# A change to a kernel

A Trainium2 kernel in raw Bass. Each change is traced through the code before it is run; then its result is given, and at the end why.

## The inputs

The reference program's inputs, by name, type and shape:

~~~text
dense_ctx: float32 [1024, 16]
ids: int32 [1024, 32]
tbl_0: float32 [1000, 16]
tbl_1: float32 [1250, 16]
tbl_2: float32 [1000, 16]
tbl_3: float32 [125000, 16]
tbl_4: float32 [1250, 16]
tbl_5: float32 [125000, 16]
tbl_6: float32 [1000, 16]
tbl_7: float32 [1250, 16]
tbl_8: float32 [1250, 16]
tbl_9: float32 [125000, 16]
tbl_10: float32 [12500, 16]
tbl_11: float32 [12500, 16]
tbl_12: float32 [125000, 16]
tbl_13: float32 [1250, 16]
tbl_14: float32 [125000, 16]
tbl_15: float32 [125000, 16]
tbl_16: float32 [12500, 16]
tbl_17: float32 [1250, 16]
tbl_18: float32 [1000, 16]
tbl_19: float32 [12500, 16]
tbl_20: float32 [12500, 16]
tbl_21: float32 [1250, 16]
tbl_22: float32 [1000, 16]
tbl_23: float32 [1250, 16]
tbl_24: float32 [1000, 16]
tbl_25: float32 [1250, 16]
tbl_26: float32 [1000, 16]
tbl_27: float32 [1250, 16]
tbl_28: float32 [12500, 16]
tbl_29: float32 [1250, 16]
tbl_30: float32 [1000, 16]
tbl_31: float32 [1250, 16]
W_top1: float32 [208, 512]
b_top1: float32 [512]
W_top2: float32 [512, 256]
b_top2: float32 [256]
W_top3: float32 [256, 1]
L0_rec_W0: float32 [32, 32, 64]
L0_rec_W1: float32 [32, 64, 64]
L0_rec_W2: float32 [32, 64, 64]
~~~

## The kernel

This version passes the check below.

~~~python
from contextlib import ExitStack
import numpy as np
import concourse.bass as bass
from concourse import mybir
F32 = mybir.dt.float32
I32 = mybir.dt.int32
BF16 = mybir.dt.bfloat16
ALU = mybir.AluOpType
ACT = mybir.ActivationFunctionType
AX_X = mybir.AxisListType.X
B, M, D = 1024, 32, 16
H = 64
P = 128
NT = B // P
SIDES, BLOCKS, ROWS = 2, 2, 32
COLS = ROWS * D
WIDE = BLOCKS * COLS
TILES = M * H // P
TILES0 = 16 * M // P
F1, F2 = 512, 256
NCTX = 16
PARTS = 3
K3 = H + NCTX
A, Bs = 0, 1
QUADS, Q = 4, 32
SLOTS = M // QUADS
TURNS = 2
V, W, X = range(3)
ROTATIONS = np.array([[1, 2, 3, 4], [6, 9, 11, 14], [12, 13, 15, 16]])
GROUPS = 16
PER_GROUP = P // GROUPS
X_ROWS = M + M // 2
PITCH = B * D + 1088
E_SHIFT = (2, 3)
LAYER0 = ((0, 0, 0), (1, 0, 1), (2, 1, 2), (3, 1, 1))
X0_GROUPS = 3
WRAP = SLOTS
PHASES = [(0, 0, A), (0, 1, A), (0, 0, Bs), (0, 2, A), (0, 1, Bs)]
for _i in range(NT):
    PHASES += [(_i, 2, A)] if _i > 0 else []
    PHASES += [(_i + 1, 0, A)] if _i + 1 < NT else []
    PHASES += [(_i, 2, Bs)]
    if _i + 1 < NT:
        PHASES += [(_i + 1, 0, Bs), (_i + 1, 1, A), (_i + 1, 1, Bs)]
NUMBER = {ph: n for n, ph in enumerate(PHASES)}
def pool_share(i, layer, side):
    if layer == 0:
        return 0
    if i == 0:
        return 4
    if i == NT - 1 or (i == NT - 2 and layer == 2):
        return 5
    if i == 1:
        return 4
    return {(1, A): 4, (1, Bs): 4, (2, A): 3, (2, Bs): 2}[layer, side]
POOL_AT = {0: (), 2: (5, 10), 3: (4, 8, 11), 4: (3, 6, 9, 11), 5: (2, 4, 6, 8, 10)}
LATE_AT = (5, 7, 9, 11)
def tile_of(turn, slot):
    return turn * SLOTS + slot % 2 * (SLOTS // 2) + slot // 2
def steps_of(i, layer, side):
    if layer == 0:
        return [("dve", tile, bank, sb) for tile, bank, sb in LAYER0]
    share = pool_share(i, layer, side)
    dve = [("dve", tile_of(turn, s), turn, s) for turn in range(TURNS)
           for s in range(SLOTS - share if turn == 0 else SLOTS)]
    pool = [("pool", tile_of(0, s), 0, s) for s in range(SLOTS - share, SLOTS)]
    out = []
    for k, step in enumerate(dve):
        at = POOL_AT[share] if (i, layer) != (0, 1) or side else LATE_AT
        while pool and at[share - len(pool)] == k:
            out.append(pool.pop(0))
        out.append(step)
    return out
STEPS = [steps_of(*ph) for ph in PHASES]
STEP_ENDS = np.cumsum([len(s) for s in STEPS]).tolist()
DVE_STEPS = [(n, k) for n, s in enumerate(STEPS) for k, step in enumerate(s) if step[0] == "dve"]
POOL_STEPS = [(n, k) for n, s in enumerate(STEPS) for k, step in enumerate(s) if step[0] == "pool"]
DVE_COUNT = {nk: c + 1 for c, nk in enumerate(DVE_STEPS)}
POOL_COUNT = {nk: c + 1 for c, nk in enumerate(POOL_STEPS)}
def step_count(n, k):
    return STEP_ENDS[n] - len(STEPS[n]) + k + 1
def last_use(n, bank):
    return max(DVE_COUNT[n, k] for k, step in enumerate(STEPS[n]) if step[0] == "dve" and step[2] == bank)
def slot_users(i, side, slot, who, count):
    return max([count[n, k] for layer in (1, 2) for n in [NUMBER[i, layer, side]]
                for k, step in enumerate(STEPS[n]) if step[0] == who and step[3] == slot], default=0)
RING, POOL_RING, ACCS, OUTS = 6, 4, 3, 2
AT_ONCE = 8
IN_PHASE = {(0, 1, A): 2, (0, 2, A): 5, (0, 1, Bs): 5, (0, 2, Bs): 6, (1, 1, A): 6,
            (1, 1, Bs): 6, (1, 2, A): 6, (1, 2, Bs): 6, (2, 1, A): 7, (2, 1, Bs): 7}
EARLY = 20
def later_gathers():
    queue = [(j, m) for j in range(2, NT) for m in range(M)]
    out = {None: queue[:AT_ONCE]}
    at = AT_ONCE
    for i, layer, side in PHASES:
        count = {0: 0, 1: (M - EARLY) // 2, 2: EARLY // 2}[layer]
        count = IN_PHASE.get((i, layer, side), 0 if i == 0 else count)
        out[i, layer, side] = queue[at:at + count]
        at += count
    return out
LATER = later_gathers()
SUM_ROWS = [(layer, side) for layer in range(3) for side in range(SIDES)]
LAST_IN3 = Bs * BLOCKS * ROWS
SUMS = {}
for _n, _ph in enumerate(PHASES[:-1]):
    SUMS.setdefault(next(m for m in range(_n + 1, len(PHASES)) if PHASES[m][1]), []).append(_ph)
def sums_after(n, k):
    at = {1: (8,), 2: (7, 9)}[len(SUMS[n])] if n in SUMS else ()
    return [SUMS[n][at.index(k)]] if k in at else []
SUMMED = [ph for n in sorted(SUMS) for ph in SUMS[n]] + [PHASES[-1]]
H1_AT, H2_AT, Y_AT = (1, Bs, 12), (2, A, 6), (2, A, 13)
PICKED = (((1, 4, 7),), ((0, 2), (6, 24)), ((8,), (13, 17)), ((21, 23, 25),), ((27, 29, 31),), ((18, 22, 26, 30),))
PICKS = [(i, g) for i in range(2) for g in range(len(PICKED))]
LINES, PER_LINE = 125, (8, 10)
MOST = max(PER_LINE)
WHOLE = 1.5 * 2 ** 23
SPREADS, HOTS = 4, 3
PICKED_FIRST = 3
ALL_PICKED = sorted(m for group in PICKED for run in group for m in run)
GATHERED = [[m for m in range(M) if i > 1 or m not in ALL_PICKED] for i in range(NT)]
LAST_ROWS = 21
FIRST_GATHERS = [[m for m in GATHERED[0] if m < X_ROWS - M], [m for m in GATHERED[0] if m >= LAST_ROWS],
                 [m for m in GATHERED[0] if X_ROWS - M <= m < LAST_ROWS]]
FIRST_SAVES = 4
LOADED_BY_ACT = (1, 4, 0, 2, 8, 13, 21, 25, 27, 31)
N_TOP_LOADS = 6
SELECTED = ((0, 0, A),)
def build(nc, ids, ctx_t, tables, sel, ident, w0a, w0b, w0d, w1, w2, wt1, bt1, wt2, bt2, wt3, out):
    with ExitStack() as stack:
        def sb(name, shape, dt=F32):
            return stack.enter_context(nc.sbuf_tensor(name, shape, dt))
        def sem(name):
            return stack.enter_context(nc.semaphore(name))
        w0_sb = sb("w0_sb", [P, TILES0, H])
        w0d_sb = sb("w0d_sb", [P, H])
        w1_sb = sb("w1_sb", [P, TILES, H])
        w2_sb = sb("w2_sb", [P, TILES, H])
        wt1_sb = sb("wt1_sb", [P, 2, F1])
        wt2_sb = sb("wt2_sb", [P, F1 // P, F2])
        wt3_sb = sb("wt3_sb", [P, F2 // P])
        bt1_sb = sb("bt1_sb", [P, F1 // P])
        bt2_sb = sb("bt2_sb", [P, F2 // P])
        idx = sb("idx", [P, NT, M], I32)
        emb = sb("emb", [P, 2, M, D])
        x0rep = sb("x0rep", [P, X0_GROUPS, SLOTS, WIDE])
        lay = sb("lay", [P, SIDES, len(E_SHIFT), WIDE])
        squares = sb("squares", [P, SIDES, WIDE])
        xk_copy = sb("xk_copy", [P, SIDES, WIDE])
        z = sb("z", [P, RING, WIDE])
        z_pool = sb("z_pool", [P, POOL_RING, WIDE])
        quotient = sb("quotient", [P, len(PER_LINE), M])
        line = sb("line", [P, 2, len(PER_LINE), M], BF16)
        rest = sb("rest", [P, 2, len(PER_LINE), M])
        count_p = sb("count_p", [P, 1])
        count_j = sb("count_j", [P, MOST])
        ident_f = sb("ident_f", [P, P])
        ident_b = sb("ident_b", [P, P], BF16)
        mask = sb("mask", [P, 2, 4 * MOST])
        select = sb("select", [P, len(E_SHIFT), P])
        layer_out = sb("layer_out", [P, OUTS, COLS])
        row_sums = sb("row_sums", [P, 2, len(SUM_ROWS), ROWS])
        in12 = sb("in12", [P, P])
        in3 = sb("in3", [K3, P])
        h1 = sb("h1", [P, F1 // P, P])
        h2 = sb("h2", [P, F2 // P, P])
        y_sb = sb("y_sb", [P, 1])
        y_last = sb("y_last", [1, P])
        flat = x0rep[:, X0_GROUPS - 1].rearrange("p s c -> p (s c)")
        lines_end = len(ALL_PICKED) * MOST * D
        lines = flat[0:LINES, 0:lines_end].rearrange("p (t c) -> p t c", c=MOST * D)
        hots_end = lines_end + HOTS * COLS
        hots = flat[0:LINES, lines_end:hots_end].rearrange("p (k c) -> p k c", c=COLS)
        chosen = flat[:, hots_end:hots_end + 2 * COLS].rearrange("p (k c) -> p k c", c=COLS)
        def per_line(m):
            return tables[m].shape[0] // LINES
        def of_group(g):
            group = [m for run in PICKED[g] for m in run]
            n = per_line(group[0])
            return group, len(group), n, PER_LINE.index(n)
        w0a_sb, w0b_sb = [z[:, n, 0:TILES0 * H].rearrange("p (t k) -> p t k", t=TILES0) for n in range(2)]
        xk = stack.enter_context(nc.psum_tensor("xk", [P, TURNS, WIDE], F32))
        acc = stack.enter_context(nc.psum_tensor("acc", [P, ACCS, COLS], F32))
        top = stack.enter_context(nc.psum_tensor("top", [P, COLS], F32))
        def spread_bank(q):
            k = q % SPREADS
            return xk[:, k // 2, k % 2 * COLS:(k % 2 + 1) * COLS]
        w0ab_in = sem("w0ab_in")
        w0_summed = sem("w0_summed")
        w0_twice_in = sem("w0_twice_in")
        w1_wrap_in = sem("w1_wrap_in")
        w2_wrap_in = sem("w2_wrap_in")
        w0_in = sem("w0_in")
        w1_in = sem("w1_in")
        w2_in = sem("w2_in")
        top_in = sem("top_in")
        idx_first_in = sem("idx_first_in")
        idx_in = sem("idx_in")
        gathered_first = [sem(f"gathered_first{g}") for g in range(len(FIRST_GATHERS))]
        gathered = [sem(f"gathered{e}") for e in range(2)]
        saved_first = sem("saved_first")
        x0_saved = [sem(f"x0_saved{e}") for e in range(2)]
        counted = sem("counted")
        constants = sem("constants")
        quotients = sem("quotients")
        lines_known = sem("lines_known")
        rests_known = sem("rests_known")
        lines_in = [sem(f"lines_in{g}") for g in range(len(PICKED))]
        spread = sem("spread")
        hot = sem("hot")
        masked = sem("masked")
        picked = sem("picked")
        cleared_out = sem("cleared_out")
        picked_out = sem("picked_out")
        w0d_in = sem("w0d_in")
        ctx_in = sem("ctx_in")
        lay_in = [[sem(f"lay_in{side}_{n}") for n in range(len(E_SHIFT))] for side in range(SIDES)]
        rows_in = [sem(f"rows_in{side}") for side in range(SIDES)]
        x0_in = [[sem(f"x0_in{g}_{s}") for s in range(SLOTS)] for g in range(X0_GROUPS)]
        squares_ready = sem("squares_ready")
        xk_copied = sem("xk_copied")
        xk_ready = [sem(f"xk_ready{turn}") for turn in range(TURNS)]
        z_ready = sem("z_ready")
        z_pool_ready = sem("z_pool_ready")
        step_done = sem("step_done")
        acc_taken = sem("acc_taken")
        reduced = sem("reduced")
        cleared = sem("cleared")
        inputs_in = sem("inputs_in")
        unit_ready = sem("unit_ready")
        unit_taken = sem("unit_taken")
        y_out = sem("y_out")
        last_out = sem("last_out")
        last_summed = sem("last_summed")
        last_in12 = sem("last_in12")
        last_in3_act = sem("last_in3_act")
        last_in3_dve = sem("last_in3_dve")
        last_h1_made = sem("last_h1_made")
        last_h1_act = sem("last_h1_act")
        last_h1_dve = sem("last_h1_dve")
        last_h2_made = sem("last_h2_made")
        last_h2_act = sem("last_h2_act")
        last_h2_dve = sem("last_h2_dve")
        last_y_made = sem("last_y_made")
        last_y_taken = sem("last_y_taken")
        x0_rows = nc.dram_tensor("x0_rows", (X_ROWS, PITCH), F32)
        w0_twice = nc.dram_tensor("w0_twice", (P // M, 2, M * TILES0 * H), F32).ap()
        w1_wrap = nc.dram_tensor("w1_wrap", (P, WRAP, H), F32)
        w2_wrap = nc.dram_tensor("w2_wrap", (P, WRAP, H), F32)
        block = stack.enter_context(nc.Block())
        def lays_before(i, side):
            return sum((j, 0, side) not in SELECTED for j in range(i + 1))
        def copied_before(n):
            return sum(PHASES[m][1] < 2 for m in range(n + 1))
        def load_w0(queue, lo, hi):
            here_by = [0 * ROTATIONS[V], 0 * ROTATIONS[W], ROTATIONS[V], 0 * ROTATIONS[X]]
            there_by = [ROTATIONS[V], ROTATIONS[W], ROTATIONS[W], ROTATIONS[X]]
            for t, q in [divmod(n, P // M) for n in range(lo, hi)]:
                shift = int(there_by[t][q] - here_by[t][q])
                r = (shift - 1) // 2
                first = 0 if shift % 2 == 0 else 1
                start = int(first - here_by[t][q]) % M
                rows = w0_twice[q].rearrange("n (r t k) -> (n r) t k", r=M, t=TILES0)[start:start + M, t, :]
                tiles = w0_sb[r::PER_GROUP, 0:TILES0:TILES0 - 1, :] if shift % 2 == 0 else w0_sb[r::PER_GROUP, 1:3, :]
                queue.dma_start(tiles, rows.rearrange("(g e) k -> g e k", e=2)).then_inc(w0_in, 16)
        def load_lines(queue, by_act):
            for g in range(len(PICKED)):
                for m in of_group(g)[0]:
                    if (m in LOADED_BY_ACT) == by_act:
                        queue.dma_start(lines[:, ALL_PICKED.index(m), 0:per_line(m) * D],
                                        tables[m].rearrange("(p j) d -> p (j d)", p=LINES)).then_inc(lines_in[g], 16)
        @block.sync
        def _(sp):
            sp.dma_start(idx[:, 0, :], ids[0:P, :]).then_inc(idx_first_in, 16)
            sp.dma_start(idx[:, 1:NT, :], ids[P:B, :].rearrange("(t p) m -> p t m", p=P)).then_inc(idx_in, 16)
            for dst, src in ((w0a_sb, w0a), (w0b_sb, w0b)):
                sp.dma_start(dst, src).then_inc(w0ab_in, 16)
            load_lines(sp, False)
            sp.wait_ge(w0_summed, 2)
            for n in range(2):
                sp.dma_start(w0_twice[:, n, :].rearrange("q (r t k) -> q r t k", r=M, t=TILES0), w0a_sb).then_inc(w0_twice_in, 16)
            def save_x0(i, lo, hi, row, done):
                dst = bass.AP(x0_rows, row * PITCH + i * P * D, [[D, P], [PITCH, hi - lo], [1, D]])
                sp.dma_start(dst, emb[:, i % 2, lo:hi, :]).then_inc(done, 16)
            def columns(i, side):
                return (i * SIDES + side) * WIDE
            def load_lay(i, side, n):
                src = bass.AP(x0_rows, E_SHIFT[n] * PITCH + columns(i, side),
                              [[2 * PITCH, GROUPS], [2 * PITCH, PER_GROUP], [1, WIDE]])
                sp.dma_start(lay[:, side, n, :], src).then_inc(lay_in[side][n], 16)
            def load_rows(i, side):
                if i == 0:
                    sp.wait_ge(cleared, 1)
                rows = X_ROWS if (i, 0, side) in SELECTED else M
                sp.dma_start(squares[0:rows, side, :],
                             bass.AP(x0_rows, columns(i, side), [[PITCH, rows], [1, WIDE]])).then_inc(rows_in[side], 16)
            def load_x0(i, side, slot):
                g = (i * SIDES + side) % X0_GROUPS
                src = bass.AP(x0_rows, slot * PITCH + columns(i, side),
                              [[2 * PITCH, GROUPS], [0, PER_GROUP], [1, WIDE]])
                sp.dma_start(x0rep[:, g, slot, :], src).then_inc(x0_in[g][slot], 16)
            def load_side(i, side):
                if i > 0:
                    sp.wait_ge(step_done, STEP_ENDS[NUMBER[i - 1, 0, side]])
                selected = (i, 0, side) in SELECTED
                if i > 0 or (selected and side == A):
                    load_rows(i, side)
                if not selected:
                    load_lay(i, side, 0)
                if i > 0:
                    load_lay(i, side, 1)
                for slot in range(SLOTS):
                    bi, bs = divmod(i * SIDES + side - X0_GROUPS, SIDES)
                    if bi >= 0:
                        sp.wait_ge(z_ready, slot_users(bi, bs, slot, "dve", DVE_COUNT))
                        used = slot_users(bi, bs, slot, "pool", POOL_COUNT)
                        if used:
                            sp.wait_ge(z_pool_ready, used)
                    load_x0(i, side, slot)
                    if slot == 1 and i == 0 and not selected:
                        load_lay(i, side, 1)
                    if slot == 3 and (i, side) == (0, A):
                        load_rows(0, Bs)
                    if slot == 3 and (i, side) == (0, A) and (0, 0, Bs) in SELECTED:
                        load_rows(0, Bs)
            sp.wait_ge(gathered_first[0], 16 * len(FIRST_GATHERS[0]))
            sp.wait_ge(picked_out, PICKED_FIRST)
            save_x0(0, 0, X_ROWS - M, 0, saved_first)
            save_x0(0, 0, X_ROWS - M, M, saved_first)
            sp.wait_ge(gathered_first[1], 16 * len(FIRST_GATHERS[1]))
            sp.wait_ge(picked_out, len(PICKED))
            save_x0(0, LAST_ROWS, M, LAST_ROWS, saved_first)
            sp.wait_ge(gathered_first[2], 16 * len(FIRST_GATHERS[2]))
            save_x0(0, X_ROWS - M, LAST_ROWS, X_ROWS - M, saved_first)
            sp.wait_ge(saved_first, 16 * FIRST_SAVES)
            load_side(0, A)
            load_side(0, Bs)
            sp.dma_start(wt1_sb[:, 0, :], wt1[0:P, :]).then_inc(top_in, 16)
            sp.dma_start(wt1_sb[0:K3, 1, :], wt1[P:P + K3, :]).then_inc(top_in, 16)
            sp.dma_start(wt2_sb[:], wt2.rearrange("(t p) n -> p t n", p=P)).then_inc(top_in, 16)
            sp.dma_start(wt3_sb[:], wt3).then_inc(top_in, 16)
            sp.dma_start(bt1_sb[:], bt1).then_inc(top_in, 16)
            sp.dma_start(bt2_sb[:], bt2).then_inc(top_in, 16)
            for i in range(1, NT):
                turn = (i + 1) // 2
                sp.wait_ge(gathered[i % 2], 16 * sum(len(GATHERED[j]) for j in range(i, 0, -2)))
                if i == 1:
                    sp.wait_ge(picked_out, len(PICKS))
                save_x0(i, 0, M, 0, x0_saved[i % 2])
                save_x0(i, 0, X_ROWS - M, M, x0_saved[i % 2])
                sp.wait_ge(x0_saved[i % 2], 32 * turn)
                load_side(i, A)
                load_side(i, Bs)
                if i > 1:
                    sp.wait_ge(unit_taken, 3 * (i - 2) + 3)
                    sp.dma_start(in3[H:K3, :], ctx_t[:, (i - 1) * P:i * P]).then_inc(ctx_in, 16)
                    sp.dma_start(out[i - 2:i - 1, :].rearrange("o p -> p o"), y_sb[:]).then_inc(y_out, 16)
            i = NT
            sp.wait_ge(unit_taken, 3 * (i - 2) + 3)
            sp.dma_start(in3[H:K3, :], ctx_t[:, (i - 1) * P:i * P]).then_inc(ctx_in, 16)
            sp.dma_start(out[i - 2:i - 1, :].rearrange("o p -> p o"), y_sb[:]).then_inc(y_out, 16)
            sp.wait_ge(last_y_taken, 1)
            sp.dma_start(out[NT - 1:NT, :], y_last[:]).then_inc(y_out, 16)
            sp.wait_ge(y_out, 16 * NT)
        @block.gpsimd
        def _(pool):
            def gather(i, m, landed):
                pool.indirect_dma_start(
                    out=emb[:, i % 2, m, :], out_offset=None, in_=tables[m],
                    in_offset=bass.IndirectOffsetOnAxis(ap=idx[:, i, m:m + 1], axis=0),
                ).then_inc(landed, 16)
            pool.iota(ident_f[:], [[1, P]], base=0, channel_multiplier=-1, allow_small_or_imprecise_dtypes=True
                      ).then_inc(counted, 1)
            pool.iota(count_p[:], [[0, 1]], base=0, channel_multiplier=1, allow_small_or_imprecise_dtypes=True
                      ).then_inc(counted, 1)
            pool.iota(count_j[:], [[1, MOST]], base=0, channel_multiplier=0, allow_small_or_imprecise_dtypes=True
                      ).then_inc(counted, 1)
            for n, first in enumerate(E_SHIFT):
                pool.iota(select[:, n, :].rearrange("p (g e) -> p g e", e=PER_GROUP), [[2, GROUPS], [2, PER_GROUP]],
                          base=first, channel_multiplier=-1, allow_small_or_imprecise_dtypes=True).then_inc(counted, 1)
            pool.wait_ge(idx_first_in, 16)
            for g, group in enumerate(FIRST_GATHERS):
                for m in group:
                    gather(0, m, gathered_first[g])
            pool.wait_ge(idx_in, 16)
            for m in GATHERED[1]:
                gather(1, m, gathered[1])
            def gather_later(j, m):
                if m == 0:
                    if j == 2:
                        pool.wait_ge(saved_first, 16 * FIRST_SAVES)
                    else:
                        pool.wait_ge(x0_saved[j % 2], 32 * ((j - 1) // 2))
                gather(j, m, gathered[j % 2])
            for j, m in LATER[None]:
                gather_later(j, m)
            for n, (i, layer, side) in enumerate(PHASES):
                if layer == 0:
                    continue
                later = LATER[i, layer, side]
                mine = [k for k, step in enumerate(STEPS[n]) if step[0] == "pool"]
                done = 0
                for c, k in enumerate(mine):
                    more = -(-len(later) * (c + 1) // len(mine))
                    for j, m in later[done:more]:
                        gather_later(j, m)
                    done = more
                    slot = STEPS[n][k][3]
                    g = i * SIDES + side
                    pool.wait_ge(x0_in[g % X0_GROUPS][slot], 16 * (g // X0_GROUPS + 1))
                    pool.wait_ge(xk_copied, copied_before(NUMBER[i, layer - 1, side]))
                    count = POOL_COUNT[n, k]
                    if count > POOL_RING:
                        pool.wait_ge(step_done, step_count(*POOL_STEPS[count - 1 - POOL_RING]))
                    pool.tensor_mul(z_pool[:, (count - 1) % POOL_RING, :], x0rep[:, g % X0_GROUPS, slot, :],
                                    xk_copy[:, side, :]).then_inc(z_pool_ready, 1)
        @block.tensor
        def _(pe):
            halves = [slice(n * H, (n + 1) * H) for n in range(2)]
            def keep_busy(count, at):
                for n in range(2 * count):
                    pe.matmul(at[halves[n % 2], :], w1_sb[:, 0, :],
                              w1_sb[:, 0:COLS // H, :].rearrange("p t k -> p (t k)"), start=True, stop=True)
            def columns_of(m, half):
                return slice(m * P + half * H, m * P + (half + 1) * H)
            def make_h1(i):
                if i == 0:
                    pe.wait_ge(top_in, 16 * N_TOP_LOADS)
                pe.wait_ge(inputs_in, i + 1)
                pe.wait_ge(ctx_in, 16 * (i + 1))
                for m in range(F1 // P):
                    for half in range(2):
                        pe.matmul(top[halves[half], m * P:(m + 1) * P], wt1_sb[:, 0, columns_of(m, half)],
                                  in12[:], start=True, stop=False)
                    for half in range(2):
                        last = pe.matmul(top[halves[half], m * P:(m + 1) * P], wt1_sb[0:K3, 1, columns_of(m, half)],
                                         in3[:], start=False, stop=True)
                last.then_inc(unit_ready, 1)
            def make_h2(i):
                pe.wait_ge(unit_taken, 3 * i + 1)
                for m in range(F2 // P):
                    for k in range(F1 // P):
                        for half in range(2):
                            last = pe.matmul(top[halves[half], m * P:(m + 1) * P], wt2_sb[:, k, columns_of(m, half)],
                                             h1[:, k, :], start=(k == 0), stop=(k == F1 // P - 1))
                last.then_inc(unit_ready, 1)
            def make_y(i):
                pe.wait_ge(unit_taken, 3 * i + 2)
                for k in range(F2 // P):
                    for half in range(2):
                        last = pe.matmul(top[halves[half], 0:1], h2[:, k, halves[half]], wt3_sb[:, k:k + 1],
                                         start=(k == 0), stop=(k == F2 // P - 1))
                last.then_inc(unit_ready, 1)
            def make_last():
                h1_bank = [xk[:, m // 2, m % 2 * COLS:m % 2 * COLS + P] for m in range(F1 // P)]
                h2_bank = [acc[:, (len(PHASES) + m) % ACCS, 0:P] for m in range(F2 // P)]
                pe.wait_ge(last_in12, 1)
                for m in range(F1 // P):
                    for half in range(2):
                        pe.matmul(h1_bank[m][halves[half], :], wt1_sb[:, 0, columns_of(m, half)], in12[:],
                                  start=True, stop=False)
                keep_busy(1, top)
                pe.wait_ge(last_in3_act, 1)
                pe.wait_ge(last_in3_dve, 1)
                pe.wait_ge(ctx_in, 16 * NT)
                for m in range(F1 // P):
                    for half in range(2):
                        op = pe.matmul(h1_bank[m][halves[half], :], wt1_sb[0:K3, 1, columns_of(m, half)], in3[:],
                                       start=False, stop=True)
                    op.then_inc(last_h1_made, 1)
                pe.wait_ge(acc_taken, len(PHASES) - 1)
                for k in range(F1 // P):
                    if k % 2 == 0:
                        pe.wait_ge(last_h1_act, k // 2 + 1)
                    else:
                        pe.wait_ge(last_h1_dve, k // 2 + 1)
                    for m in range(F2 // P):
                        for half in range(2):
                            op = pe.matmul(h2_bank[m][halves[half], :], wt2_sb[:, k, columns_of(m, half)], h1[:, k, :],
                                           start=(k == 0), stop=(k == F1 // P - 1))
                        if k == F1 // P - 1:
                            op.then_inc(last_h2_made, 1)
                pe.wait_ge(last_h2_act, 1)
                pe.matmul(top[0:1, 0:P], wt3_sb[:, 0:1], h2[:, 0, :], start=True, stop=False)
                pe.wait_ge(last_h2_dve, 1)
                pe.matmul(top[0:1, 0:P], wt3_sb[:, 1:2], h2[:, 1, :], start=False, stop=True).then_inc(last_y_made, 1)
            def spread_lines(q):
                i, g = PICKS[q]
                group, _, _, kind = of_group(g)
                pe.wait_ge(lines_known, i + 1)
                if q >= SPREADS:
                    pe.wait_ge(hot, q - SPREADS + 1)
                for t, m in enumerate(group):
                    op = pe.matmul(spread_bank(q)[0:LINES, t * P:(t + 1) * P],
                                   line[:, i, kind, m:m + 1].to_broadcast([P, LINES]), ident_b[:], start=True, stop=True)
                op.then_inc(spread, 1)
            def pick(q):
                _, g = PICKS[q]
                group, _, n, _ = of_group(g)
                pe.wait_ge(lines_in[g], 16 * len(group))
                pe.wait_ge(hot, q + 1)
                if q >= ACCS:
                    pe.wait_ge(cleared_out, q - ACCS + 1)
                for t, m in enumerate(group):
                    op = pe.matmul(acc[:, q % ACCS, t * n * D:(t + 1) * n * D], hots[:, q % HOTS, t * P:(t + 1) * P],
                                   lines[:, ALL_PICKED.index(m), 0:n * D], start=True, stop=True)
                op.then_inc(picked, 1)
            pe.wait_ge(constants, 1)
            for q in range(SPREADS):
                spread_lines(q)
            for q in range(len(PICKS)):
                pick(q)
                if q + SPREADS < len(PICKS):
                    spread_lines(q + SPREADS)
            def select_rows(n, layout):
                i, _, side = PHASES[n]
                pe.wait_ge(rows_in[side], 16 * (i + 1))
                for c in range(BLOCKS):
                    for half in range(2):
                        op = pe.matmul(xk[halves[half], layout, c * COLS:(c + 1) * COLS], select[:, layout, halves[half]],
                                       squares[:, side, c * COLS:(c + 1) * COLS], start=True, stop=True)
                op.then_inc(xk_ready[layout], 1)
            pe.wait_ge(w1_in, 16 * 12)
            pe.wait_ge(constants, 2)
            pe.wait_ge(hot, len(PICKS))
            for layout in range(len(E_SHIFT)):
                select_rows(0, layout)
            pe.wait_ge(w0_in, 16 * 16)
            pe.wait_ge(w0d_in, 16)
            for n, (i, layer, side) in enumerate(PHASES):
                w = {0: w0_sb, 1: w1_sb, 2: w2_sb}[layer]
                bank = acc[:, n % ACCS, :]
                if (i, layer, side) == (0, 2, A):
                    pe.wait_ge(w2_in, 16 * 12)
                if n >= ACCS:
                    pe.wait_ge(acc_taken, n - ACCS + 1)
                elif n:
                    pe.wait_ge(cleared_out, len(PICKS))
                for k, (who, tile, _, _) in enumerate(STEPS[n]):
                    if i > 0 and (layer, side, k) == H1_AT:
                        make_h1(i - 1)
                    if i > 0 and (layer, side, k) == H2_AT:
                        make_h2(i - 1)
                    if i > 0 and (layer, side, k) == Y_AT:
                        make_y(i - 1)
                    if who == "pool":
                        src = z_pool[:, (POOL_COUNT[n, k] - 1) % POOL_RING, :]
                        pe.wait_ge(z_pool_ready, POOL_COUNT[n, k])
                    else:
                        src = z[:, (DVE_COUNT[n, k] - 1) % RING, :]
                        pe.wait_ge(z_ready, DVE_COUNT[n, k])
                    last = k == len(STEPS[n]) - 1
                    if layer == 0 and last:
                        pe.wait_ge(squares_ready, i * SIDES + side + 1)
                        for c in range(BLOCKS):
                            pe.matmul(bank[c * H:(c + 1) * H, :], w0d_sb[:],
                                      squares[:, side, c * COLS:(c + 1) * COLS],
                                      start=False, stop=False)
                    for c in range(BLOCKS):
                        mm = pe.matmul(bank[c * H:(c + 1) * H, :], w[:, tile, :], src[:, c * COLS:(c + 1) * COLS],
                                       start=(k == 0), stop=last)
                    mm.then_inc(step_done, 1)
                    if n == 0:
                        keep_busy(2 if k < 2 else 0, top)
            make_last()
        @block.scalar
        def _(act):
            def make_wrap(wrap, src, done):
                for at, t in ((0, TILES - WRAP // 2), (WRAP // 2, 0)):
                    act.dma_start(bass.AP(wrap, at * H, [[WRAP * H, P], [1, WRAP // 2 * H]]),
                                  src[:, t:t + WRAP // 2, :].rearrange("p t k -> p (t k)")).then_inc(done, 16)
            def load_w(dst, src, tiles, done, pieces):
                half = SLOTS // 2
                for turn, lo, hi, h, t in pieces:
                    for odd in range(2):
                        at = turn * SLOTS + odd * half
                        rows = bass.AP(src, ((odd * H + h) * tiles + t) * H,
                                       [[(PER_GROUP * tiles + 1) * H, hi - lo], [tiles * H, PER_GROUP], [1, half * H]])
                        act.dma_start(dst[lo * PER_GROUP:hi * PER_GROUP, at:at + half, :].rearrange("p t k -> p (t k)"),
                                      rows).then_inc(done, 16)
            STRAIGHT = ((0, 0, 8, 0, 0), (0, 8, 12, 0, 8), (1, 0, 4, Q, 0), (1, 4, 12, 0, 4))
            WRAPPED = ((0, 12, 16, Q, 0), (1, 12, 16, 0, 0))
            load_lines(act, True)
            act.wait_ge(cleared, 1)
            act.dma_start(w0d_sb[0:M, :], w0d).then_inc(w0d_in, 16)
            make_wrap(w1_wrap, w1, w1_wrap_in)
            load_w(w1_sb, w1.tensor, TILES, w1_in, STRAIGHT)
            act.wait_ge(w0_twice_in, 32)
            load_w0(act, 0, TILES0 * P // M)
            act.wait_ge(w1_wrap_in, 32)
            load_w(w1_sb, w1_wrap, WRAP, w1_in, WRAPPED)
            def square(i, side):
                act.wait_ge(rows_in[side], 16 * (i + 1))
                of_side = squares[0:M, side, :]
                act.activation(of_side, of_side, ACT.Square).then_inc(squares_ready, 1)
            def square_selected(n):
                for turn in range(TURNS):
                    act.wait_ge(xk_ready[turn], n + 1)
                i, _, side = PHASES[n]
                square(i, side)
            def fill_first(n):
                if PHASES[n] in SELECTED:
                    return
                i, layer, side = PHASES[n]
                if layer == 0 and n:
                    square(i, side)
                if n:
                    act.wait_ge(z_ready, last_use(n - 1, 0))
                if layer == 0:
                    act.wait_ge(lay_in[side][0], 16 * lays_before(i, side))
                    src = lay[:, side, 0, :]
                else:
                    act.wait_ge(xk_copied, copied_before(NUMBER[i, layer - 1, side]))
                    src = xk_copy[:, side, :]
                act.activation(xk[:, 0, :], src, ACT.Copy).then_inc(xk_ready[0], 1)
            def fill_first_at_once(n):
                i, layer, side = PHASES[n]
                bank = acc[:, (n - 1) % ACCS, :]
                act.wait_ge(step_done, STEP_ENDS[n - 1])
                for c in range(BLOCKS):
                    for half in range(2):
                        op = act.activation(xk[half * H:(half + 1) * H, 0, c * COLS:(c + 1) * COLS],
                                            bank[c * H:(c + 1) * H, :], ACT.Relu)
                op.then_inc(xk_ready[0], 1)
            def fill_second(n):
                if PHASES[n] in SELECTED:
                    return
                i, layer, side = PHASES[n]
                if n:
                    act.wait_ge(z_ready, last_use(n - 1, 1))
                if layer == 0:
                    act.wait_ge(lay_in[side][1], 16 * lays_before(i, side))
                    act.activation(xk[:, 1, :], lay[:, side, 1, :], ACT.Copy).then_inc(xk_ready[1], 1)
                else:
                    act.wait_ge(xk_copied, copied_before(NUMBER[i, layer - 1, side]))
                    for q in range(QUADS):
                        other = q ^ 1
                        op = act.activation(xk[q * Q:(q + 1) * Q, 1, :],
                                            xk_copy[other * Q:(other + 1) * Q, side, :], ACT.Copy)
                    op.then_inc(xk_ready[1], 1)
            def evacuate(n):
                i, layer, side = PHASES[n]
                bank = acc[:, n % ACCS, :]
                act.wait_ge(step_done, STEP_ENDS[n])
                if layer < 2:
                    for c in range(BLOCKS):
                        for half in range(2):
                            op = act.activation(xk_copy[half * H:(half + 1) * H, side, c * COLS:(c + 1) * COLS],
                                                bank[c * H:(c + 1) * H, :], ACT.Relu)
                    op.then_inc(xk_copied, 1)
                if n >= OUTS:
                    act.wait_ge(reduced, SUMMED.index(PHASES[n - OUTS]) + 1)
                act.activation(layer_out[:, n % OUTS, :], bank, ACT.Relu).then_inc(acc_taken, 1)
            def inputs(i, rows=range(len(SUM_ROWS))):
                if i > 0:
                    act.wait_ge(unit_ready, 3 * (i - 1) + 1)
                for row in rows:
                    layer, side = SUM_ROWS[row]
                    dst = in12[layer * H:(layer + 1) * H, :] if layer < 2 else in3[0:H, :]
                    act.wait_ge(reduced, SUMMED.index((i, layer, side)) + 1)
                    for c in range(BLOCKS):
                        at = (side * BLOCKS + c) * ROWS
                        op = act.activation(dst[:, at:at + ROWS], row_sums[c * H:(c + 1) * H, i % 2, row, :], ACT.Copy)
                if row == len(SUM_ROWS) - 1:
                    op.then_inc(inputs_in, 1)
                elif row == rows[-1]:
                    op.then_inc(last_in12, 1)
            def take_h1(i):
                if i == 0:
                    act.wait_ge(top_in, 16 * N_TOP_LOADS)
                act.wait_ge(unit_ready, 3 * i + 1)
                for m in range(F1 // P):
                    op = act.activation(h1[:, m, :], top[:, m * P:(m + 1) * P], ACT.Relu,
                                        bias=bt1_sb[:, m:m + 1])
                op.then_inc(unit_taken, 1)
            def take_h2(i):
                act.wait_ge(unit_ready, 3 * i + 2)
                for m in range(F2 // P):
                    op = act.activation(h2[:, m, :], top[:, m * P:(m + 1) * P], ACT.Relu,
                                        bias=bt2_sb[:, m:m + 1])
                op.then_inc(unit_taken, 1)
            def take_y(i):
                act.wait_ge(unit_ready, 3 * i + 3)
                if i > 0:
                    act.wait_ge(y_out, 16 * i)
                act.activation(y_sb[:], top[:, 0:1], ACT.Copy).then_inc(unit_taken, 1)
            taken = 0
            for n, (i, layer, side) in enumerate(PHASES):
                short = n > 0 and PHASES[n - 1][1] == 0
                before_top = PHASES[n - 1][0] - 1 if n > 0 and PHASES[n - 1][1:] == H2_AT[:2] else None
                if before_top == -1:
                    before_top = None
                before = n - 1 if not short else 0
                if layer:
                    before = max(before, NUMBER[i, layer - 1, side] + 1)
                if n == 1:
                    square_selected(n - 1)
                    fill_first_at_once(n)
                while taken < before:
                    evacuate(taken)
                    taken += 1
                if n != 1:
                    fill_first(n)
                if i > 0 and (layer, side) == (2, A):
                    inputs(i - 1)
                if before_top is not None:
                    take_h2(before_top)
                fill_second(n)
                if n == 1:
                    make_wrap(w2_wrap, w2, w2_wrap_in)
                    act.wait_ge(x0_in[0][SLOTS - 1], 16)
                    load_w(w2_sb, w2.tensor, TILES, w2_in, STRAIGHT)
                    act.wait_ge(w2_wrap_in, 32)
                    load_w(w2_sb, w2_wrap, WRAP, w2_in, WRAPPED)
                    act.dma_start(in3[H:K3, :], ctx_t[:, 0:P]).then_inc(ctx_in, 16)
                if short:
                    while taken < n:
                        evacuate(taken)
                        taken += 1
                if (layer, side) == (2, A) and i > 0:
                    take_h1(i - 1)
                if before_top is not None:
                    take_y(before_top)
            while taken < len(PHASES) - 1:
                evacuate(taken)
                taken += 1
            inputs(NT - 1, range(len(SUM_ROWS) - 1))
            bank = acc[:, taken % ACCS, :]
            act.wait_ge(step_done, STEP_ENDS[taken])
            act.wait_ge(reduced, SUMMED.index(PHASES[taken - OUTS]) + 1)
            for n in range(2):
                cols = slice(n * COLS // 2, (n + 1) * COLS // 2)
                act.activation(layer_out[:, taken % OUTS, cols], bank[:, cols], ACT.Relu).then_inc(last_out, 1)
            act.wait_ge(last_summed, 2)
            act.activation(in3[0:H, LAST_IN3:LAST_IN3 + ROWS], row_sums[0:H, (NT - 1) % 2, len(SUM_ROWS) - 1, :], ACT.Copy
                           ).then_inc(last_in3_act, 1)
            for m in range(0, F1 // P, 2):
                act.wait_ge(last_h1_made, m + 1)
                act.activation(h1[:, m, :], xk[:, m // 2, 0:P], ACT.Relu, bias=bt1_sb[:, m:m + 1]
                               ).then_inc(last_h1_act, 1)
            act.wait_ge(last_h2_made, 1)
            act.activation(h2[:, 0, :], acc[:, len(PHASES) % ACCS, 0:P], ACT.Relu, bias=bt2_sb[:, 0:1]
                           ).then_inc(last_h2_act, 1)
            act.wait_ge(last_y_made, 1)
            act.activation(y_last[:], top[0:1, 0:P], ACT.Copy).then_inc(last_y_taken, 1)
        @block.vector
        def _(dve):
            dve.memset(w0d_sb[:], 0.0)
            dve.memset(squares[:], 0.0).then_inc(cleared, 1)
            dve.wait_ge(counted, 3 + len(E_SHIFT))
            for dst, src in ((ident_b, ident_f), (select, select)):
                dve.tensor_single_scalar(dst[:], src[:], 0.0, ALU.is_equal).then_inc(constants, 1)
            def split_ids(i):
                for kind, n in enumerate(PER_LINE):
                    op = dve.tensor_scalar(quotient[:, kind, :], idx[:, i, :], (n - 1) / 2, 1 / n, ALU.subtract, ALU.mult)
                op.then_inc(quotients, 1)
                dve.wait_ge(quotients, 2 * i + 1)
                dve.tensor_single_scalar(quotient[:], quotient[:], WHOLE, ALU.add).then_inc(quotients, 1)
                dve.wait_ge(quotients, 2 * i + 2)
                dve.tensor_single_scalar(line[:, i], quotient[:], WHOLE, ALU.subtract).then_inc(lines_known, 1)
                dve.wait_ge(lines_known, i + 1)
                for kind, n in enumerate(PER_LINE):
                    op = dve.scalar_tensor_tensor(rest[:, i, kind, :], line[:, i, kind, :], -float(n), idx[:, i, :],
                                                  ALU.mult, ALU.add)
                op.then_inc(rests_known, 1)
            def find_lines(q):
                _, count, _, _ = of_group(PICKS[q][1])
                dve.wait_ge(spread, q + 1)
                if q >= HOTS:
                    dve.wait_ge(picked, q - HOTS + 1)
                dve.tensor_scalar(hots[:, q % HOTS, 0:count * P], spread_bank(q)[0:LINES, 0:count * P],
                                  count_p[0:LINES, 0:1], None, ALU.is_equal).then_inc(hot, 1)
            def run_of(tile, m):
                return tile[:, m[0]:m[-1] + 1:m[1] - m[0] if len(m) > 1 else 1]
            def find_rows(q):
                i, g = PICKS[q]
                _, _, n, kind = of_group(g)
                dve.wait_ge(rests_known, i + 1)
                at = 0
                for run in PICKED[g]:
                    shape = [P, len(run), n]
                    op = dve.tensor_tensor(mask[:, q % 2, at * n:(at + len(run)) * n].rearrange("p (t j) -> p t j", j=n),
                                           run_of(rest[:, i, kind], run).unsqueeze(2).to_broadcast(shape),
                                           count_j[:, 0:n].unsqueeze(1).to_broadcast(shape), ALU.is_equal)
                    at += len(run)
                op.then_inc(masked, 1)
            def clear_others(q):
                _, count, n, _ = of_group(PICKS[q][1])
                dve.wait_ge(picked, q + 1)
                dve.wait_ge(masked, q + 1)
                wide = count * n * D
                dve.tensor_tensor(chosen[:, q % 2, 0:wide].rearrange("p (r d) -> p r d", d=D),
                                  acc[:, q % ACCS, 0:wide].rearrange("p (r d) -> p r d", d=D),
                                  mask[:, q % 2, 0:count * n].unsqueeze(2).to_broadcast([P, count * n, D]), ALU.mult
                                  ).then_inc(cleared_out, 1)
            def take_rows(q):
                i, g = PICKS[q]
                _, count, n, _ = of_group(g)
                dve.wait_ge(cleared_out, q + 1)
                rows = chosen[:, q % 2, 0:count * n * D].rearrange("p (t j d) -> p t d j", j=n, d=D)
                at = 0
                for run in PICKED[g]:
                    op = dve.tensor_reduce(run_of(emb[:, i], run), rows[:, at:at + len(run)], AX_X, ALU.add)
                    at += len(run)
                op.then_inc(picked_out, 1)
            dve.wait_ge(idx_first_in, 16)
            split_ids(0)
            find_lines(0)
            find_rows(0)
            find_lines(1)
            for q in range(len(PICKS)):
                if q == len(PICKED) - SPREADS:
                    dve.wait_ge(idx_in, 16)
                    split_ids(1)
                clear_others(q)
                if q + 1 < len(PICKS):
                    find_rows(q + 1)
                if q + 2 < len(PICKS):
                    find_lines(q + 2)
                take_rows(q)
                if q == 0:
                    dve.wait_ge(w0ab_in, 32)
                    dve.tensor_add(w0a_sb[:, 0:TILES0 - 1, :], w0a_sb[:, 0:TILES0 - 1, :], w0b_sb[:, 0:TILES0 - 1, :]
                                   ).then_inc(w0_summed, 1)
                    last = P - M
                    dve.tensor_add(w0a_sb[0:last, TILES0 - 1, :], w0a_sb[0:last, TILES0 - 1, :],
                                   w0b_sb[0:last, TILES0 - 1, :]).then_inc(w0_summed, 1)
            def sum_over_d(phase):
                i, layer, side = phase
                n = NUMBER[phase]
                dve.wait_ge(acc_taken, n + 1)
                dve.tensor_reduce(row_sums[:, i % 2, SUM_ROWS.index((layer, side)), :],
                                  layer_out[:, n % OUTS, :].rearrange("p (b d) -> p b d", d=D), AX_X, ALU.add
                                  ).then_inc(reduced, 1)
            for n, (i, layer, side) in enumerate(PHASES):
                g = i * SIDES + side
                filled = [False, False]
                mine = [(k, step) for k, step in enumerate(STEPS[n]) if step[0] == "dve"]
                for c, (k, (_, _, bank, other)) in enumerate(mine):
                    count = DVE_COUNT[n, k]
                    if count > RING:
                        dve.wait_ge(step_done, step_count(*DVE_STEPS[count - 1 - RING]))
                    if not filled[bank]:
                        dve.wait_ge(xk_ready[bank], n + 1)
                        filled[bank] = True
                    if layer < 2:
                        dve.wait_ge(x0_in[g % X0_GROUPS][other], 16 * (g // X0_GROUPS + 1))
                    src = x0rep[:, g % X0_GROUPS, other, :]
                    dve.tensor_mul(z[:, (count - 1) % RING, :], xk[:, bank, :], src).then_inc(z_ready, 1)
                    for phase in sums_after(n, c):
                        sum_over_d(phase)
            n = len(PHASES) - 1
            sums = row_sums[:, (NT - 1) % 2, len(SUM_ROWS) - 1, :]
            for half in range(2):
                dve.wait_ge(last_out, half + 1)
                rows = layer_out[:, n % OUTS, half * COLS // 2:(half + 1) * COLS // 2]
                dve.tensor_reduce(sums[:, half * ROWS // 2:(half + 1) * ROWS // 2],
                                  rows.rearrange("p (b d) -> p b d", d=D), AX_X, ALU.add).then_inc(last_summed, 1)
            dve.wait_ge(last_summed, 2)
            dve.tensor_copy(in3[0:H, LAST_IN3 + ROWS:LAST_IN3 + 2 * ROWS], sums[H:P, :]).then_inc(last_in3_dve, 1)
            for m in range(1, F1 // P, 2):
                dve.wait_ge(last_h1_made, m + 1)
                dve.tensor_scalar(h1[:, m, :], xk[:, m // 2, COLS:COLS + P], bt1_sb[:, m:m + 1], 0.0, ALU.add, ALU.max
                                  ).then_inc(last_h1_dve, 1)
            dve.wait_ge(last_h2_made, 2)
            dve.tensor_scalar(h2[:, 1, :], acc[:, (len(PHASES) + 1) % ACCS, 0:P], bt2_sb[:, 1:2], 0.0, ALU.add, ALU.max
                              ).then_inc(last_h2_dve, 1)
def kernel(**inputs):
    import ml_dtypes
    import concourse.bacc as bacc
    from concourse.bass_utils import run_bass_kernel_spmd
    f = {k: np.asarray(v) for k, v in inputs.items()}
    row = np.arange(M)
    pick = np.zeros((M, TILES + 1 + len(ROTATIONS), P), np.float32)
    for p in range(P):
        for t in range(TILES):
            pick[2 * t + p // H, t, p] = 1
        pick[p % M, TILES, p] = 1
        for r in range(len(ROTATIONS)):
            pick[(p + ROTATIONS[r, p // M]) % M, TILES + 1 + r, p] = 1
    sel = np.concatenate([pick] * PARTS).astype(ml_dtypes.bfloat16)
    here_by = np.stack([0 * ROTATIONS[V], 0 * ROTATIONS[W], ROTATIONS[V], 0 * ROTATIONS[X]])
    there_by = ROTATIONS[[V, W, W, X]]
    assert sorted((there_by - here_by).ravel()) == list(range(1, 17)) and (there_by - here_by)[-1, -1] == 16
    here = (row + here_by[:, :, None]) % M
    there = (row + there_by[:, :, None]) % M
    w0 = f["L0_rec_W0"]
    as_w0 = lambda w: np.ascontiguousarray(w.reshape(TILES0, P, H).transpose(1, 0, 2))
    as_w = lambda w: np.ascontiguousarray(w.reshape(TILES, P, H).transpose(1, 0, 2))
    arrays = {
        "ids": f["ids"],
        "ctx_t": np.ascontiguousarray(f["dense_ctx"].T),
        **{f"tbl_{m}": f[f"tbl_{m}"] for m in range(M)},
        "sel": sel,
        "ident": np.eye(P, dtype=ml_dtypes.bfloat16),
        "w0a": as_w0(w0[here, there]),
        "w0b": as_w0(w0[there, here]),
        "w0d": np.ascontiguousarray(w0[row, row]),
        "w1": as_w(f["L0_rec_W1"]),
        "w2": as_w(f["L0_rec_W2"]),
        "wt1": f["W_top1"],
        "bt1": np.ascontiguousarray(f["b_top1"].reshape(F1 // P, P).T),
        "wt2": f["W_top2"],
        "bt2": np.ascontiguousarray(f["b_top2"].reshape(F2 // P, P).T),
        "wt3": np.ascontiguousarray(f["W_top3"].reshape(F2 // P, P).T),
    }
    nc = bacc.Bacc("TRN2", target_bir_lowering=False, num_devices=1)
    ap = {n: nc.dram_tensor(n, a.shape, mybir.dt.from_np(a.dtype), kind="ExternalInput").ap()
          for n, a in arrays.items()}
    out = nc.dram_tensor("y", (NT, P), F32, kind="ExternalOutput").ap()
    build(nc, ap["ids"], ap["ctx_t"], [ap[f"tbl_{m}"] for m in range(M)], ap["sel"], ap["ident"], ap["w0a"],
          ap["w0b"], ap["w0d"], ap["w1"], ap["w2"], ap["wt1"], ap["bt1"], ap["wt2"], ap["bt2"], ap["wt3"], out)
    r = run_bass_kernel_spmd(nc, [arrays], core_ids=[0])
    return r.results[0]["y"].reshape(B, 1)
~~~

## The check

Each version is built for the chip and then run in the instruction-level simulator with its race detector on. The run must end, and the outputs must be finite and agree with the reference within bounds. A version can fail by a data race, a semaphore race, a deadlock, NaN or inf, wrong values, a read of memory that it has not written, or a refusal by the build. The simulator fills memory that was never written with NaN and refuses most reads of bytes that still belong to an earlier tile.

## Change 1, to the kernel above

~~~diff
--- before.py
+++ after.py
@@ -220,6 +220,7 @@
         squares_ready = sem("squares_ready")
         xk_copied = sem("xk_copied")
         xk_ready = [sem(f"xk_ready{turn}") for turn in range(TURNS)]
+        half_filled = sem("half_filled")
         z_ready = sem("z_ready")
         z_pool_ready = sem("z_pool_ready")
         step_done = sem("step_done")
@@ -550,7 +551,7 @@
                         src = z[:, (DVE_COUNT[n, k] - 1) % RING, :]
                         pe.wait_ge(z_ready, DVE_COUNT[n, k])
                     last = k == len(STEPS[n]) - 1
-                    if layer == 0 and last:
+                    if layer == 0 and k == (2 if n == 0 else len(STEPS[n]) - 1):
                         pe.wait_ge(squares_ready, i * SIDES + side + 1)
                         for c in range(BLOCKS):
                             pe.matmul(bank[c * H:(c + 1) * H, :], w0d_sb[:],
@@ -560,8 +561,8 @@
                         mm = pe.matmul(bank[c * H:(c + 1) * H, :], w[:, tile, :], src[:, c * COLS:(c + 1) * COLS],
                                        start=(k == 0), stop=last)
                     mm.then_inc(step_done, 1)
-                    if n == 0:
-                        keep_busy(2 if k < 2 else 0, top)
+                    if n == 0 and k == 0:
+                        keep_busy(1, top)
             make_last()
         @block.scalar
         def _(act):
@@ -617,10 +618,8 @@
                 i, layer, side = PHASES[n]
                 bank = acc[:, (n - 1) % ACCS, :]
                 act.wait_ge(step_done, STEP_ENDS[n - 1])
-                for c in range(BLOCKS):
-                    for half in range(2):
-                        op = act.activation(xk[half * H:(half + 1) * H, 0, c * COLS:(c + 1) * COLS],
-                                            bank[c * H:(c + 1) * H, :], ACT.Relu)
+                for half in range(2):
+                    op = act.activation(xk[half * H:(half + 1) * H, 0, 0:COLS], bank[0:H, :], ACT.Relu)
                 op.then_inc(xk_ready[0], 1)
             def fill_second(n):
                 if PHASES[n] in SELECTED:
@@ -835,6 +834,12 @@
             for n, (i, layer, side) in enumerate(PHASES):
                 g = i * SIDES + side
                 filled = [False, False]
+                if n == 1:
+                    dve.wait_ge(step_done, STEP_ENDS[0])
+                    for half in range(2):
+                        op = dve.tensor_single_scalar(xk[half * H:(half + 1) * H, 0, COLS:WIDE], acc[H:P, 0, :], 0.0, ALU.max)
+                    op.then_inc(half_filled, 1)
+                    dve.wait_ge(half_filled, 1)
                 mine = [(k, step) for k, step in enumerate(STEPS[n]) if step[0] == "dve"]
                 for c, (k, (_, _, bank, other)) in enumerate(mine):
                     count = DVE_COUNT[n, k]
~~~

### Trace

1. The hunks in order.
 - A new semaphore `half_filled`.
 - In the tensor block, the `w0d_sb` matmuls of layer 0 move: for n == 0 from the last step (k = 3) to k = 2; for other n they stay at the last step.
 - `keep_busy` on `top` shrinks to one call after k == 0 of phase 0.
 - `fill_first_at_once(1)` on ScalarE now writes only xk[:, 0, 0:COLS], from `bank[0:H]` of acc bank 0.
 - VectorE, at n == 1, waits `step_done`, writes xk[:, 0, COLS:WIDE] from `acc[H:P, 0, :]`, increments `half_filled` and waits for it.

2. Banks. COLS = 32*16 = 512 fp32 = 2 KiB, one bank. `xk` is [P, 2, 1024]: four banks. `acc` has three, `top` one; eight in all. xk[:, 0, 0:512] is bank 0 and xk[:, 0, 512:1024] is bank 1. The ScalarE and VectorE destinations are therefore different banks.

3. Sources. ScalarE reads `bank[0:H, :]`, acc bank (n-1) % 3 = 0, partitions 0-63, quadrants 0 and 1. VectorE reads `acc[H:P, 0, :]`, partitions 64-127, quadrants 2 and 3 of the same bank, possibly at the same time. Is that a PSUM bank conflict? The Trainium skill's PSUM page says that accesses in different quadrants of one bank may happen together, measured clean; only the same bank and quadrant collides. No shared quadrant here.

4. What follows on ScalarE at n == 1. The order is `square_selected(0)`, `fill_first_at_once(1)`, then `while taken < before`. For n = 1, PHASES[1] = (0, 1, A); PHASES[0][1] == 0, so `short` is true and `before` starts at 0. Layer is 1, so before = max(0, NUMBER[0, 0, A] + 1) = 1. `evacuate(0)` runs right after the fill. Its xk_copy activations read `bank[c * H:(c + 1) * H, :]` for c = 0 then c = 1, twice each. Then `layer_out` reads the whole bank. With c = 1 ScalarE reads acc bank 0, partitions 64-127, which is the region VectorE reads twice in its new instructions. Does anything order these?

5. ScalarE's sequence after `step_done` >= STEP_ENDS[0] = 4: two fills (partitions 0-63), two copies with c = 0 (partitions 0-63), two copies with c = 1 (partitions 64-127), then the full read. The waits inside: `act.wait_ge(step_done, STEP_ENDS[n])`, already met; `if n >= OUTS` is false for n = 0. None depends on `half_filled`; no line but the VectorE one waits on that semaphore. VectorE's two `tensor_single_scalar` start from the same `step_done` wait. So ScalarE's c = 1 read and VectorE's read of quadrants 2 and 3 of acc bank 0 have no semaphore ordering.

6. Are they separated in time? ScalarE must run four activations of 512 elements first. The skill's ScalarE page gives 186 ns + 0.833·512, about 613 ns each with immediate operands, less about 93 ns overlap: roughly 4 * 520 = 2.1 µs before the c = 1 read. VectorE PSUM instructions of 512 fp32 at 1x cost, by (120 + 512)/0.96, about 660 ns each, two about 1.3 µs. On that estimate VectorE finishes first, if it arrives on time. Is VectorE ready at the wait? Before n == 1 it issued phase 0's four `tensor_mul`; z for the last is needed by the `step_done` it waits on, so VectorE has finished phase 0. `SUMS` for phase 0: the next phase with layer nonzero is n = 1, so SUMS[1] = [phase 0], emitted at c = 8 of n = 1. Nothing sits between. VectorE reaches the wait before `step_done` reaches 4. ScalarE also has `square_selected` before; if it is late, `step_done` reaches 4 late too, since PE waits `squares_ready` first, and the separation stays the same.

7. Separation by timing, then, is about 0.8 µs, with no ordering. Does a reader against a reader count as a race? Bytes are only read by both, so there is no data hazard; a collision needs the same cycle. The listed failure includes a PSUM bank conflict among unordered accesses. Existing code for comparison: VectorE reads xk bank 0 while ScalarE writes other banks, and acc is read by VectorE only in `clear_others` and at the tail. In `clear_others` the reads precede phase n. At the tail, acc banks (len + m) % 3 with m = 0 and 1 differ. A detector that judged by order alone would report the step 5 pair; one that judged by actual overlap would not. The Trainium skill describes the collision by simultaneous access.

8. Write side of xk. Old contents of xk bank 1: `select_rows(0, 0)` by TensorE, read by VectorE in phase 0. The new VectorE write follows on VectorE after `step_done` >= 4, which needs `z_ready` 4, hence all muls of phase 0 complete. ScalarE's write to bank 0 rests on the same wait. `square` writes SBUF only. Clean.

9. Readers of the new half. Phase 1's `tensor_mul` reads xk[:, 0, :] over both banks. `half_filled` is incremented by the second VectorE op and waited; the first is earlier in the same in-order queue, with the second writing other partitions (64-127). Does the wait cover the first? Completion on VectorE is in order, as its queue is strict FIFO with a drain after each op. ScalarE's half: `xk_ready[0]` is waited as `n + 1` = 2; `select_rows(0, 0)` gives 1 and ScalarE's second activation gives 2. Count unchanged.

10. Values. Before: destination columns block c from acc rows c*H to (c+1)*H, both halves. Now c = 0 on ScalarE, c = 1 on VectorE with max(x, 0) = Relu. Same. Operand legality: one PSUM input, fp32 PSUM output, immediate scalar; 64 partitions starting at 64 into start 0 or 64, as the tail's `sums[H:P, :]` into `in3[0:H]` also crosses partitions on VectorE. Legal.

11. Moved w0d matmuls. At n = 0, k = 2: k = 0 has start=True for both c halves, so k = 2 accumulates; `stop` stays on k = 3. LAYER0 has four steps so k = 2 exists. PE waits `squares_ready` >= 1 before step 2. ScalarE gives it in `square_selected(0)`, needing `xk_ready` 1 on both turns and `rows_in[A]`; all come before. No wait on step 3, so no cycle. VectorE step 3 does not depend on PE's steps (RING is 6).

12. In-place squaring against `select_rows`: ScalarE waits both `xk_ready`, as before. `keep_busy(1, top)` writes `top` only, read later after `make_h1` restarts it.

13. Weighing. Every value, count and wait closes. The riskiest access is ScalarE's c = 1 read of acc bank 0 quadrants 2-3 in `evacuate(0)`, unordered against VectorE's read of the same quadrants; both only read, and four activations precede it by about 2.1 µs against 1.3 µs. A pass is forecast, with the bank conflict as the main alternative.

Verdict before the run: it passes the check (chance of passing: 68 in 100).

### Result

The version failed with a data race.

~~~text
PsumBankConflict: PSUM bank conflict (core 0): Activation READ(acc) and the earlier DVE READ(acc) both use PSUM bank 4, partitions 64-95, and nothing orders them: the earlier instruction is DVE instruction #80 and engine Activation is only synchronized with DVE instructions through #78.
Prior Instruction I-5085 : DVE TensorScalarPtr out=[dt.float32@xk_set+131584:[[2048, 64], [1, 512]]] in=[dt.float32@acc_set+98304:[[1536, 64], [1, 512]], 0] op0=AluOpType.max reverse0=False op1=AluOpType.bypass reverse1=False apply_transpose=False is_tensor_scalar_addr=False is_scalar_tensor_tensor=False is_tensor_tensor_scan=False negate_second_output=False  update:S[half_filled]++1
Current Instruction I-3993 : ACT Activation out=[dt.float32@xk_copy_set+512:[[2048, 64], [1, 512]]] in=[dt.float32@acc_set+98304:[[1536, 64], [1, 512]], 0, 1, 0] func=ActivationFunctionType.Relu 
~~~

## Trying a fix

Steps 4 and 5 found it: the message's Activation READ with out `xk_copy_set+512` is the c = 1 copy in `evacuate(0)`, and DVE instruction #80 is one of the new reads of `acc[H:P, 0, :]`. ScalarE is synchronized only through #78, so it must wait on `half_filled` before c = 1.

~~~diff
--- before.py
+++ after.py
@@ -644,4 +644,6 @@
                 if layer < 2:
                     for c in range(BLOCKS):
+                        if n == 0 and c == 1:
+                            act.wait_ge(half_filled, 1)
                         for half in range(2):
                             op = act.activation(xk_copy[half * H:(half + 1) * H, side, c * COLS:(c + 1) * COLS],
~~~

The second VectorE read carries the increment, so the wait orders both reads before ScalarE's c = 1 copies and the full `layer_out` read. The c = 0 reads stay in quadrants 0 and 1. VectorE needs only `step_done` at 4 to reach the increment, so no cycle arises, and `acc_taken` carries the order on to TensorE's reuse of the bank. A hidden fault in the moved `w0d_sb` matmuls is the remaining risk, and it looks small. Chance of passing: 90 in 100.

The patched version passed the check.

The run confirms that the added wait satisfies the check; the patched version was not run on a chip. It cures the fault: `half_filled` rides on the second VectorE read, so ScalarE's c = 1 copies and the whole `layer_out` read come after both reads. It gives up only the freedom of those ScalarE reads to overlap them; the c = 0 copies stay free. The moved `w0d_sb` matmuls and the smaller `keep_busy` were not tested alone.

## Why change 1 failed

The rule that decides is that two engines' accesses to one PSUM bank and quadrant need an order even when both only read. The failing run's message and the Trainium skill's PSUM page both support it. Before the change ScalarE alone read acc bank 0 after phase 0, in its own program order, so no wait between ScalarE and VectorE was needed there.

On a chip, overlapping reads raise `PSUM_COLLISION`, status 1004, and mostly return wrong data, by that page. The missing order is therefore a real hazard. Whether these reads overlap in a given execution was not run.

The trace in hindsight. Step 5 found the exact pair and said it had "no semaphore ordering". Step 6 then estimated durations ("2.1 µs" against "1.3 µs"), and step 7 asked "Does a reader against a reader count as a race?", leaving open whether order or overlap decides. Step 13 let the estimate win with "both only read". Step 7's "Bytes are only read by both, so there is no data hazard" is false, since colliding reads mostly return wrong data. The other unchecked assumption was that a time gap stands in for a wait. The PSUM page counts a ScalarE read with a VectorE read as a collision and asks for a semaphore guard by bank and quadrant.

The printed check lists a data race and does not name a bank conflict, so step 7's "The listed failure includes a PSUM bank conflict among unordered accesses" is not in its text. The first run settled the question by judging order. Steps 3 to 5 already held what was needed, and the patched version passed with one wait on that pair.

Step 9 also rests partly on "a drain after each op" for completion, although the VectorE page says the drain is not a visibility fence. The passing run does not test that argument alone.

To carry over. When a second engine is given an access to a PSUM bank, a read included, list every other engine's access to that bank and quadrant and find the wait, or the chain of waits, that orders each pair; a shared start wait and estimated durations do not order the two against each other.
